# A change to a kernel

A Trainium2 kernel in Tile. Each change is traced through the code before it is run; then its result is given, and at the end why.

## The inputs

The reference program's inputs, by name, type and shape:

~~~text
x: float32 [32, 128, 1024]
ctx_4096: float32 [32, 128, 1024]
mask_Bx1x4096_ff1: float32 [32, 1, 1024]
L0_xattn_W_in: float32 [384, 128]
L0_xattn_b_in: float32 [384]
L0_xattn_W_out: float32 [128, 128]
L0_xattn_b_out: float32 [128]
L1_xattn_W1: float32 [6, 6]
L1_xattn_g1: float32 [6]
L1_xattn_b1: float32 [6]
L1_xattn_W2: float32 [3, 6]
L1_xattn_g2: float32 [3]
L1_xattn_b2: float32 [3]
L1_xattn_W3: float32 [1, 3]
L1_xattn_g3: float32 [1]
L1_xattn_b3: float32 [1]
~~~

## The kernel

This version passes the check below. Parts that the changes do not touch are left out, as marked.

~~~python
# ... lines 1 to 5 stand in the diff
from concourse.masks import make_identity
from concourse._compat import with_exitstack
F32 = mybir.dt.float32
U32 = mybir.dt.uint32
I32 = mybir.dt.int32
BF16 = mybir.dt.bfloat16
AF = mybir.ActivationFunctionType
ALU = mybir.AluOpType
AX = mybir.AxisListType
P = 128
HEADS = 8
CHUNK = 64
KNN = 30
EPS = 1e-5
TINY = 1e-20
NEG = -1e9
# ... lines 22 to 27 stand in the diff
    x_d, ctx_d, mask_d = aps["x"], aps["ctx_4096"], aps["mask_Bx1x4096_ff1"]
    B, C, T = x_d.shape
    assert C == P and T == 1024
    NJ = T // P
    NH = T // 512
    NCH = T // CHUNK
    E = NJ * KNN
    SL = 32
    DH = C // HEADS
    const = ctx.enter_context(tc.tile_pool(name="const", bufs=1))
    dram = ctx.enter_context(tc.tile_pool(name="dram", bufs=1, space=bass.MemoryType.DRAM))
    ident = const.tile([P, P], F32, tag="ident", name="ident")
    make_identity(nc, ident)
    identb = const.tile([P, P], BF16, tag="identb", name="identb")
    nc.vector.tensor_copy(identb, ident)
    hmask = const.tile([P, HEADS], F32, tag="hmask", name="hmask")
    nc.gpsimd.memset(hmask, 1.0)
    nc.gpsimd.affine_select(
        out=hmask, in_=hmask, compare_op=ALU.is_ge, fill=0.0, base=0,
        pattern=[[-DH, HEADS]], channel_multiplier=1,
    )
    nc.gpsimd.affine_select(
        out=hmask, in_=hmask, compare_op=ALU.is_ge, fill=0.0, base=DH - 1,
        pattern=[[DH, HEADS]], channel_multiplier=-1,
    )
    neghalf = const.tile([P, 3], F32, tag="neghalf", name="neghalf")
    nc.vector.memset(neghalf, -0.5)
    avg = const.tile([P, P], F32, tag="avg", name="avg")
    nc.vector.memset(avg, 1.0 / P)
    ones3 = const.tile([P, P], BF16, tag="ones3", name="ones3")
# ... lines 58 to 60 left out
    left = NEG
    for _ in range(3):
        m, e = math.frexp(left)
        piece = math.ldexp(round(m * 256.0), e - 8)
        pieces.append(piece)
        left -= piece
    assert left == 0.0
    neg3 = const.tile([P, 1], F32, tag="neg3", name="neg3")
    nc.gpsimd.memset(neg3, pieces[2])
    for i in (1, 0):
        nc.gpsimd.affine_select(
            out=neg3, in_=neg3, compare_op=ALU.is_ge, fill=pieces[i], base=-1 - i,
            pattern=[[0, 1]], channel_multiplier=1,
        )
    pi = const.tile([P, 4], I32, tag="pi", name="pi")
# ... lines 76 to 78 left out
    pf = const.tile([P, 8], F32, tag="pf", name="pf")
    nc.vector.tensor_copy(pf[:, 0:3], pi[:, 0:3])
    pcol, lo_p, n4c = pf[:, 0:1], pf[:, 3:4], pf[:, 4:5]
    nc.vector.tensor_scalar(pf[:, 5:6], pf[:, 2:3], 24.0, None, ALU.is_lt)
    nc.vector.tensor_scalar_add(lo_p, pf[:, 1:2], 1.0)
    nc.vector.tensor_mul(lo_p, lo_p, pf[:, 5:6])
    nc.vector.tensor_scalar_add(lo_p, lo_p, -1.0)
    nc.vector.tensor_sub(n4c, pcol, pf[:, 2:3])
    nc.vector.tensor_scalar_mul(n4c, n4c, 1.0 / 32.0)
# ... lines 88 to 95 stand in the diff
        out=sel, in_=sel, compare_op=ALU.is_ge, fill=0.0, base=0,
        pattern=[[-32, 4], [-8, 3]], channel_multiplier=1,
    )
    nc.gpsimd.affine_select(
        out=sel, in_=sel, compare_op=ALU.is_ge, fill=0.0, base=7,
        pattern=[[32, 4], [8, 3]], channel_multiplier=-1,
    )
    sel2 = sel.rearrange("p e c -> p (e c)")
    win = const.tile([P, 3 * C], F32, tag="win", name="win")
    nc.sync.dma_start(win, aps["W_inT"])
    wout = const.tile([P, C], F32, tag="wout", name="wout")
    nc.sync.dma_start(wout, aps["W_outT"])
    cols = const.tile([P, 5], F32, tag="cols", name="cols")
    b_in = aps["L0_xattn_b_in"]
    for i in range(3):
        nc.sync.dma_start(cols[:, i : i + 1], b_in[i * C : (i + 1) * C].unsqueeze(1))
    nc.sync.dma_start(cols[:, 3:4], aps["L0_xattn_b_out"].unsqueeze(1))
    nc.vector.tensor_scalar_mul(cols[:, 4:5], cols[:, 0:1], 1.0 / math.sqrt(DH))
    bk, bv, bo, bq = cols[:, 1:2], cols[:, 2:3], cols[:, 3:4], cols[:, 4:5]
    bkm = const.tile([P, HEADS], F32, tag="bkm", name="bkm")
    nc.vector.tensor_scalar(bkm, hmask, bk, None, ALU.mult)
    def spread(name, n):
        t = const.tile([P, n], F32, tag=name, name=name)
# ... lines 119 to 121 left out
        nc.sync.dma_start(t, w.partition_broadcast(P))
# ... lines 123 to 130 left out
    we = const.tile([P, 6, 3], F32, tag="we", name="we")
    nc.vector.tensor_add(we, w1[:, :, 0:3], w1[:, :, 3:6])
    nc.vector.tensor_add(we, we, wm.to_broadcast([P, 6, 3]))
    wef = we.rearrange("p j f -> p (j f)")
    def linear(dst, srcs, w, first):
        nc.scalar.mul(dst, srcs[0], w[:, first : first + 1])
        for i, s in enumerate(srcs[1:], 1):
            nc.vector.scalar_tensor_tensor(
                dst, s, w[:, first + i : first + i + 1], dst, ALU.mult, ALU.add
            )
    def root(pool, dst, v, shape, tag):
        rc = pool.tile(shape, F32, tag=f"{tag}_rc", name=f"{tag}_rc")
        nc.scalar.activation(dst, v, AF.Sqrt)
        nc.vector.reciprocal(rc, dst)
        nc.gpsimd.tensor_mul(rc, rc, v)
        nc.gpsimd.tensor_add(rc, rc, dst)
        nc.gpsimd.tensor_scalar(dst, rc, 0.5, None, ALU.mult)
    x1_d = [dram.tile([P, T], F32, tag=f"x1_{b}", name=f"x1_{b}") for b in range(B)]
    xt_d = [dram.tile([P, T], F32, tag=f"xt_{b}", name=f"xt_{b}") for b in range(B)]
    sph_d = [dram.tile([P, 3 * E], F32, tag=f"sph_{b}", name=f"sph_{b}") for b in range(B)]
    hl_d = [
        [dram.tile([2 * SL, P], BF16, tag=f"hl_{b}_{j}", name=f"hl_{b}_{j}") for j in range(NJ)]
        for b in range(B)
    ]
    nb_d = [
        dram.tile([4, 2 * SL, NJ, 32], BF16, tag=f"nb_{b}", name=f"nb_{b}") for b in range(B)
    ]
    st1 = const.tile([P, 6, B, 6], F32, tag="st1", name="st1")
    PAIRS = ((0, 1), (0, 2), (1, 2))
    with ExitStack() as part:
# ... lines 161 to 170 stand in the diff
            nc.gpsimd.memset(v, 0.0)
            vxs.append(v)
            for name, rows in (("mb3", mb3s), ("nx3", nx3s)):
# ... lines 174 to 221 stand in the diff
                for c in range(8):
                    t0 = (g * 8 + c) * CHUNK
                    for d in range(2):
                        nc.tensor.matmul(
                            ps[d * CHUNK : (d + 1) * CHUNK, c, :, :],
                            cx[:, t0 : t0 + CHUNK],
                            win[:, 2 * C : 3 * C].rearrange(
                                "p (a e f) -> p a e f", e=2, f=DH
                            )[:, :, d, :],
                            start=True,
                            stop=True,
                        )
                for d in range(2):
# ... lines 235 to 241 stand in the diff
            nc.tensor.matmul(ps, win[:, 0:C], cx[:, sl], start=True, stop=True)
            nc.scalar.activation(qT, ps, AF.Identity, bias=bq, scale=1.0 / math.sqrt(DH))
            kx = p2.tile([P, HEADS, 512], F32, tag="kx", name=f"kx_{b}_{h}")
            ps = ps_1.tile([P, 512], F32, tag="ps1", name=f"ps_k_{b}_{h}")
            nc.tensor.matmul(ps, win[:, C : 2 * C], cx[:, sl], start=True, stop=True)
            for i in range(HEADS):
                nc.scalar.activation(
                    kx[:, i, :], ps, AF.Identity,
                    bias=bkm[:, i : i + 1], scale=hmask[:, i : i + 1],
                )
            proj[b, h] = (qT, kx)
        def scores(s):
            b, h, pr = s // NJ, s % NJ // 4, s % 4
            qT, kx = proj[b, h]
            sc = ps_sc.tile([P, HEADS, CHUNK], F32, tag="sc", name=f"sc_{s}")
            for e in range(2):
                te = pr * P + e * CHUNK
                tg = h * 512 + te
                dst = sc[e * CHUNK : (e + 1) * CHUNK, :, :]
                nc.tensor.matmul(
                    dst, qT[:, te : te + CHUNK], kx[:, :, te : te + CHUNK],
                    start=True, stop=False,
                )
                nc.tensor.matmul(
                    dst,
                    ones3[:, 0:CHUNK],
                    mb3s[b % 2][:, tg : tg + CHUNK]
                    .unsqueeze(1)
                    .to_broadcast([P, HEADS, CHUNK]),
                    start=False,
                    stop=True,
                )
            pairs[s] = sc
        def exponents(s):
            sc = pairs[s]
            mx = p2.tile([P, HEADS], F32, tag="mx", name=f"mx_{s}")
            nc.vector.tensor_reduce(mx, sc, AX.X, ALU.max, negate=True)
            pr_t = p2.tile([P, HEADS, CHUNK], F32, tag="pr", name=f"pr_{s}")
            sm = p2.tile([P, HEADS, 1], F32, tag="sm", name=f"sm_{s}")
            for i in range(HEADS):
                nc.scalar.activation(
                    pr_t[:, i, :], sc[:, i, :], AF.Exp, bias=mx[:, i : i + 1],
# ... lines 284 to 306 stand in the diff
                        vxs[b % 2][:, ch, hp, :, :],
                        pts[:, hp, e * CHUNK : (e + 1) * CHUNK],
# ... lines 309 to 330 stand in the diff
        def norm1(b):
            mv = p2.tile([P, 2], F32, tag="lnmv", name=f"lnmv_{b}")
# ... lines 333 to 340 stand in the diff
            nc.vector.reciprocal(rc, sd)
            nc.gpsimd.tensor_mul(rc, rc, mv[:, 1:2])
# ... lines 343 to 355 stand in the diff
                for c in range(4):
                    t0 = (g * 4 + c) * P
                    nc.tensor.transpose(px[:, c, :], r[:, t0 : t0 + P], ident)
                nc.scalar.copy(xt[:, g * 512 : (g + 1) * 512], px.rearrange("p a b -> p (a b)"))
# ... lines 360 to 367 stand in the diff
                nc.tensor.matmul(
# ... lines 369 to 375 stand in the diff
        def eight(s, i):
            ds, top, idx = near[s]
            sl = slice(i * 8, (i + 1) * 8)
            nc.vector.max(top[:, sl], ds)
# ... lines 380 to 401 stand in the diff
            for e in range(4):
                nc.sync.dma_start(
                    lb[e * 32 : (e + 1) * 32, :],
                    d[SL + e * 8 : SL + (e + 1) * 8, :]
# ... lines 406 to 419 stand in the diff
                pg = ps_g.tile([P, 512], F32, tag="g", name=f"ps_g_{s}_{r}")
                for i in range(3):
                    for e in range(4):
                        nc.tensor.matmul(
                            pg[e * 32 : (e + 1) * 32, :],
                            tp[:, i, :],
                            oh[:, e * 1024 + r * 512 : e * 1024 + (r + 1) * 512],
                            start=(i == 0),
                            stop=(i == 2),
                        )
                pgs.append(pg)
            near[s] = (lb, pgs)
# ... lines 432 to 438 stand in the diff
                    lb[:, r * 512 : (r + 1) * 512], lo_p, pg, ALU.is_equal, ALU.mult,
                )
                for k in range(r * 4, r * 4 + 4):
                    nc.tensor.matmul(
                        pr.rearrange("p (e k) c -> p k e c", k=8)[:, k],
                        mk[:, k, :],
                        sel2,
# ... lines 446 to 483 stand in the diff
            G.tensor_scalar(sph[:, 0, :], rc[:, 0, :], 0.5, None, ALU.mult)
            G.tensor_scalar(ax[:, 0, :], rc[:, 1, :], 0.5, None, ALU.mult)
# ... lines 486 to 511 stand in the diff
            for i, (u, v) in enumerate(PAIRS):
                s = p1.tile([P, E], F32, tag=f"h_s{i}", name=f"h_s{i}_{b}")
                G.tensor_add(s, sph[:, u, :], sph[:, v, :])
                sums.append(s)
            yield
            for c in range(3):
                V.bn_stats(st1[:, c, b, :], sph[:, c, :])
            yield
# ... lines 520 to 593 stand in the diff
        nc.scalar.activation(
            dst, src, AF.Identity, bias=s[:, i : i + 1], scale=a[:, i : i + 1]
        )
        nc.vector.scalar_tensor_tensor(dst, dst, SLOPE, dst, ALU.mult, ALU.max)
    with ExitStack() as part:
        q1 = part.enter_context(tc.tile_pool(name="q1", bufs=1))
        q2 = part.enter_context(tc.tile_pool(name="q2", bufs=2))
        ps_q = part.enter_context(tc.tile_pool(name="ps_q", bufs=2, space=bass.MemoryType.PSUM))
        S = q1.tile([P, B, 3, E], F32, tag="S", name="S")
        for b in range(B):
            nc.sync.dma_start(S[:, b, :, :].rearrange("p c e -> p (c e)"), sph_d[b])
        def moments(layer, n, stats):
            name = f"bn{layer}"
            t = lambda tag, m: q1.tile([P, m], F32, tag=f"{name}{tag}", name=f"{name}{tag}")
            mv = q1.tile([P, n, 2], F32, tag=f"{name}mv", name=f"{name}mv")
            for i in range(n):
                nc.vector.bn_aggr(mv[:, i, :], stats[:, i, :, :])
            m, v, vs = t("m", n), t("v", n), t("vs", n)
            pm = ps_q.tile([P, n], F32, tag="psq", name=f"{name}pm")
            nc.vector.tensor_copy(v, mv[:, :, 0])
# ... lines 614 to 617 left out
            nc.vector.tensor_add(v, v, mv[:, :, 1])
# ... lines 619 to 622 left out
        def norm(layer, n, m, v):
# ... lines 624 to 628 left out
            sd = q1.tile([P, n], F32, tag=f"{name}sd", name=f"{name}sd")
# ... lines 630 to 682 left out
        a2, s2 = norm(1, 3, *moments(1, 3, st2))
# ... lines 684 to 694 left out
    r1 = ctx.enter_context(tc.tile_pool(name="r1", bufs=1))
    r2 = ctx.enter_context(tc.tile_pool(name="r2", bufs=2))
    r3 = ctx.enter_context(tc.tile_pool(name="r3", bufs=3))
    ps_s = ctx.enter_context(tc.tile_pool(name="ps_s", bufs=3, space=bass.MemoryType.PSUM))
# ... lines 699 to 714 left out
    def weights(b):
        hi = r2.tile([P, NJ, 32], BF16, tag="hi", name=f"hi_{b}")
        co = r2.tile([P, NJ, 32], BF16, tag="co", name=f"co_{b}")
        for a in range(4):
            rows = slice(a * 32, (a + 1) * 32)
# ... lines 720 to 725 left out
        m = r2.tile([P, NJ, 1], F32, tag="am", name=f"am_{b}")
# ... lines 727 to 733 left out
        at = r2.tile([P, NJ, 32], F32, tag="at", name=f"at_{b}")
# ... lines 735 to 743 left out
    built, held, sums = {}, {}, {}
    def build(t):
        b, j = t // NJ, t % NJ
        if j == 0:
            held[b] = weights(b)
        hi, co, ap = held[b]
        h32 = r3.tile([P, 1, 32, 32], BF16, tag="h32", name=f"h32_{t}")
        nc.scalar.copy(h32[:, 0], hi[:, j, :].unsqueeze(2).to_broadcast([P, 32, 32]))
        oh = r3.tile([P, 32, 4, 32], BF16, tag="oh", name=f"oh3_{t}")
        nc.vector.tensor_tensor(
            oh.rearrange("p g a i -> p a g i"),
            h32.to_broadcast([P, 4, 32, 32]),
            ihi.to_broadcast([P, 4, 32, 32]),
            ALU.is_equal,
        )
        yield
        eq = r2.tile([P, 32, 32], BF16, tag="eq", name=f"eq_{t}")
        nc.vector.tensor_tensor(
            eq, co[:, j : j + 1, :].to_broadcast([P, 32, 32]), ilo, ALU.is_equal
        )
        bm = r3.tile([P, 3, 32, 32], BF16, tag="bm", name=f"bm_{t}")
        for i in range(3):
            nc.vector.tensor_mul(
                bm[:, i], eq, ap[:, i, j : j + 1, :].to_broadcast([P, 32, 32])
            )
        built[t] = (oh, bm)
    def load1(b):
        xb = r2.tile([P, T], F32, tag="x1", name=f"x1r_{b}")
        nc.sync.dma_start(xb, x1_d[b])
# ... lines 773 to 798 stand in the diff
        nc.vector.tensor_add(xs, xs, acc.rearrange("p c g a -> p c a g"))
        if h == NH - 1:
            nc.sync.dma_start(out[b], xb)
    loaded = {0: load1(0)}
    NT = B * NJ
# ... lines 804 to 848 stand in the diff
    import concourse.tile as _tile
    from concourse import mybir as _mybir
    from concourse.bass_utils import run_bass_kernel_spmd as _run
    given = {k: _np.asarray(v) for k, v in inputs.items()}
    given["W_inT"] = given.pop("L0_xattn_W_in").T
    given["W_outT"] = given.pop("L0_xattn_W_out").T
    nc = _bacc.Bacc("TRN2", target_bir_lowering=False, num_devices=1)
    arrays, aps = {}, {}
    for name, a in given.items():
        a = _np.ascontiguousarray(a)
        arrays[f"in_{name}_dram"] = a
        aps[name] = nc.dram_tensor(
# ... lines 861 to 867 left out
~~~

## The check

Each version is built for the chip and then run in the instruction-level simulator with its race detector on. The run must end, and the outputs must be finite and agree with the reference within bounds. A version can fail by a data race, a semaphore race, a deadlock, NaN or inf, wrong values, a read of memory that it has not written, or a refusal by the build. The simulator fills memory that was never written with NaN and refuses most reads of bytes that still belong to an earlier tile. Tile gives a tile its slot at its first write; tiles of one tag take their slots in the order in which the code first writes them, while other ready work may be reordered; a deadlock over slots is found when the kernel is built.

## Change 1, to the kernel above

~~~diff
--- before.py
+++ after.py
@@ -1,5 +1,5 @@
 import math
-from contextlib import ExitStack
+from contextlib import ExitStack, contextmanager
 import concourse.bass as bass
 import concourse.tile as tile
 from concourse import mybir
@@ -22,6 +22,26 @@
 SLOPE = 0.2
 GONE = -3.0e38
 PI = math.pi
+@contextmanager
+def written_order(tc):
+    block = tc.nc.cur_bb
+    traced = block.bb.instructions
+    last = traced[-1]
+    yield
+    assert tc.nc.cur_bb is block
+    start = next(k for k in reversed(range(len(traced))) if traced[k] is last) + 1
+    before = {}
+    for i in traced[start:]:
+        if i.engine in before:
+            tc.add_manual_dep(
+                i,
+                before[i.engine].name,
+                mybir.DependencyInfo(
+                    mybir.DependencyClass.NoSync, mybir.DependencyReason.DATA
+                ),
+                reason="written order",
+            )
+        before[i.engine] = i
 @with_exitstack
 def kernel_body(ctx: ExitStack, tc: tile.TileContext, aps: dict, out: bass.AP):
     nc = tc.nc
@@ -88,8 +108,10 @@
     after0, after1 = pf[:, 6:7], pf[:, 7:8]
     nc.vector.tensor_scalar(after0, pcol, 1.0, None, ALU.is_ge)
     nc.vector.tensor_scalar(after1, pcol, 2.0, None, ALU.is_ge)
-    self2 = const.tile([P, 2], BF16, tag="self2", name="self2")
-    nc.vector.tensor_copy(self2, pcol.to_broadcast([P, 2]))
+    own2 = const.tile([P, NJ, 2, 2], BF16, tag="own2", name="own2")
+    nc.vector.tensor_copy(own2[:, :, 0, :], pcol.unsqueeze(2).to_broadcast([P, NJ, 2]))
+    for j in range(NJ):
+        nc.vector.memset(own2[:, j, 1, :], float(j))
     sel = const.tile([P, 4, 3], F32, tag="sel", name="sel")
     nc.gpsimd.memset(sel, 1.0)
     nc.gpsimd.affine_select(
@@ -161,10 +183,10 @@
         p1 = part.enter_context(tc.tile_pool(name="p1", bufs=1))
         p2 = part.enter_context(tc.tile_pool(name="p2", bufs=2))
         p3 = part.enter_context(tc.tile_pool(name="p3", bufs=3))
-        ps_pd = part.enter_context(tc.tile_pool(name="ps_pd", bufs=1, space=bass.MemoryType.PSUM))
+        ps_pd = part.enter_context(tc.tile_pool(name="ps_pd", bufs=2, space=bass.MemoryType.PSUM))
         ps_sc = part.enter_context(tc.tile_pool(name="ps_sc", bufs=1, space=bass.MemoryType.PSUM))
         ps_g = part.enter_context(tc.tile_pool(name="ps_g", bufs=2, space=bass.MemoryType.PSUM))
-        ps_1 = part.enter_context(tc.tile_pool(name="ps_1", bufs=3, space=bass.MemoryType.PSUM))
+        ps_1 = part.enter_context(tc.tile_pool(name="ps_1", bufs=2, space=bass.MemoryType.PSUM))
         vxs, mb3s, nx3s = [], [], []
         for i in range(2):
             v = p1.tile([P, NCH, 4, 2, DH], F32, tag=f"vx{i}", name=f"vx{i}")
@@ -174,48 +196,61 @@
                 m = p1.tile([P, T], BF16, tag=f"{name}{i}", name=f"{name}{i}")
                 nc.gpsimd.memset(m, 0.0)
                 rows.append(m)
-        def load(b):
-            cx = p2.tile([P, T], F32, tag="cx", name=f"cx_{b}", bufs=3)
+        def load_ctx(b):
+            cx = p2.tile([P, T], F32, tag="cx", name=f"cx_{b}")
             nc.sync.dma_start(cx, ctx_d[b])
+            per[b] = dict(cx=cx)
+        def load_mask(b):
+            mb = p2.tile([P, T], F32, tag="mb", name=f"mb_{b}")
+            nc.sync.dma_start(mb, mask_d[b, 0].partition_broadcast(P))
+            per[b].update(mb=mb)
+        def load_rest(b):
             xb = p2.tile([P, T], F32, tag="xb", name=f"xb_{b}")
             nc.sync.dma_start(xb, x_d[b])
-            mb = p2.tile([P, T], F32, tag="mb", name=f"mb_{b}")
-            nc.sync.dma_start(mb, mask_d[b, 0].partition_broadcast(P))
-            return cx, xb, mb
-        def prepare(b, cx):
+            per[b].update(xb=xb)
+        def squares(b):
+            cx = per[b]["cx"]
             sq = p1.tile([P, T], F32, tag="sq", name=f"sq_{b}")
             nc.scalar.activation(sq, cx, AF.Square)
-            nx3 = nx3s[b % 2]
             nf = p1.tile([3, T], F32, tag="nf", name=f"nf_{b}")
-            nt = p1.tile([3, T], F32, tag="sq", name=f"nt_{b}")
             for h in range(NH):
                 sl = slice(h * 512, (h + 1) * 512)
                 pn = ps_1.tile([3, 512], F32, tag="ps1", name=f"ps_n_{b}_{h}")
                 nc.tensor.matmul(pn, neghalf, sq[:, sl], start=True, stop=True)
                 nc.scalar.copy(nf[:, sl], pn)
-            for after in (after0, after1):
-                nc.gpsimd.tensor_copy(nx3[0:3, :], nf)
-                nc.gpsimd.tensor_scalar(nt, nx3[0:3, :], after[0:3, :], None, ALU.mult)
-                nc.gpsimd.tensor_sub(nf, nf, nt)
-            nc.gpsimd.tensor_copy(nx3[0:3, :], nf)
             pc = ps_1.tile([P, NJ, 4], F32, tag="ps1", name=f"ps_c_{b}")
             for j in range(NJ):
                 nc.tensor.transpose(pc[:, j, 0:3], cx[0:3, j * P : (j + 1) * P], ident[0:3, 0:3])
             tf = p2.tile([P, 3, NJ], F32, tag="tf", name=f"tf_{b}")
             nc.scalar.copy(tf, pc[:, :, 0:3].rearrange("p j c -> p c j"))
+            per[b].update(nf=nf, tf=tf)
+        def split_squares(b, turn):
+            nx3, nf = nx3s[b % 2], per[b]["nf"]
+            if turn < 2:
+                after = (after0, after1)[turn]
+                nt = p1.tile([3, T], F32, tag="nt", name=f"nt_{b}_{turn}")
+                nc.gpsimd.tensor_copy(nx3[0:3, :], nf)
+                nc.gpsimd.tensor_scalar(nt, nx3[0:3, :], after[0:3, :], None, ALU.mult)
+                nc.gpsimd.tensor_sub(nf, nf, nt)
+            else:
+                nc.gpsimd.tensor_copy(nx3[0:3, :], nf)
+        def split_channels(b):
             tp = p2.tile([P, 3, 32], BF16, tag="tp", name=f"tp_{b}", bufs=3)
+            tf = per[b]["tf"]
             nc.gpsimd.memset(tp, 0.0)
             for i in range(3):
                 dst = tp[:, i, 0:24].rearrange("p (c j) -> p c j", c=3)
                 nc.gpsimd.tensor_copy(dst, tf)
                 if i < 2:
                     nc.gpsimd.tensor_sub(tf, tf, dst)
-            return nx3, tp
+            rel = p2.tile([P, 3, E], F32, tag="rel", name=f"rel_{b}")
+            per[b].update(tp=tp, rel=rel)
+        def mask_bias(b):
+            nc.gpsimd.tensor_scalar(
+                mb3s[b % 2][0:3, :], per[b]["mb"][0:3, :], 0.0, neg3[0:3, :], ALU.is_le, ALU.mult
+            )
         def values(b):
-            cx, xb, mb = per[b][0]
-            nc.gpsimd.tensor_scalar(
-                mb3s[b % 2][0:3, :], mb[0:3, :], 0.0, neg3[0:3, :], ALU.is_le, ALU.mult
-            )
+            cx = per[b]["cx"]
             vx = vxs[b % 2]
             for g in range(NCH // 8):
                 ps = ps_1.tile([P, 8, 4, DH], F32, tag="ps1", name=f"ps_v_{b}_{g}")
@@ -235,7 +270,7 @@
                     rows = slice(d * CHUNK, (d + 1) * CHUNK)
                     nc.scalar.copy(vx[rows, g * 8 : g * 8 + 8, :, d, :], ps[rows])
         def project(b, h):
-            cx = per[b][0][0]
+            cx = per[b]["cx"]
             sl = slice(h * 512, (h + 1) * 512)
             qT = p2.tile([P, 512], F32, tag="qT", name=f"qT_{b}_{h}")
             ps = ps_1.tile([P, 512], F32, tag="ps1", name=f"ps_q_{b}_{h}")
@@ -284,23 +319,29 @@
                     accum_out=sm[:, i, :],
                 )
             pairs[s] = (pr_t, sm)
-        def attend(s):
-            b, h, pr = s // NJ, s % NJ // 4, s % 4
-            pr_t, sm = pairs.pop(s)
+        def normalize(s):
+            pr_t, sm = pairs[s]
             nc.vector.reciprocal(sm, sm)
             nc.gpsimd.tensor_mul(pr_t, pr_t, sm.to_broadcast([P, HEADS, CHUNK]))
-            flat = pr_t.rearrange("p h k -> p (h k)")
+        def turned(s):
+            flat = pairs[s][0].rearrange("p h k -> p (h k)")
             pt = ps_1.tile([P, 4, P], F32, tag="ps1", name=f"ps_pt_{s}")
             for hp in range(4):
                 nc.tensor.transpose(pt[:, hp, :], flat[:, hp * P : (hp + 1) * P], ident)
+            pairs[s] = pt
+        def turned_copy(s):
             pts = p2.tile([P, 4, P], F32, tag="pts", name=f"pts_{s}")
-            nc.scalar.copy(pts, pt)
+            nc.scalar.copy(pts, pairs[s])
+            pairs[s] = pts
+        def attend(s):
+            b, h, pr = s // NJ, s % NJ // 4, s % 4
+            pts = pairs.pop(s)
             if pr == 0:
-                outs[b, h] = ps_1.tile([P, 512], F32, tag="ot", name=f"ps_ot_{b}_{h}", bufs=1)
-            ot = outs[b, h]
+                outs[b, h] = p2.tile([P, 512], F32, tag="ots", name=f"ots_{b}_{h}")
+            ot = ps_1.tile([P, P], F32, tag="ps1", name=f"ps_ot_{s}")
             for e in range(2):
                 ch = (h * 512 + pr * P) // CHUNK + e
-                o0 = pr * P + e * CHUNK
+                o0 = e * CHUNK
                 for hp in range(4):
                     nc.tensor.matmul(
                         ot[hp * 32 : (hp + 1) * 32, o0 : o0 + CHUNK],
@@ -309,22 +350,23 @@
                         start=True,
                         stop=True,
                     )
-            if pr == 3:
-                ots = p2.tile([P, 512], F32, tag="ots", name=f"ots_{b}_{h}", bufs=1)
-                nc.scalar.activation(ots, outs.pop((b, h)), AF.Identity, bias=bv)
-                y = ps_1.tile([P, 512], F32, tag="ps1", name=f"ps_y_{b}_{h}")
-                nc.tensor.matmul(y, wout, ots, start=True, stop=True)
-                outs[b, h] = y
+            nc.scalar.activation(
+                outs[b, h][:, pr * P : (pr + 1) * P], ot, AF.Identity, bias=bv
+            )
+        def attended(b, h):
+            y = ps_1.tile([P, 512], F32, tag="ps1", name=f"ps_y_{b}_{h}")
+            nc.tensor.matmul(y, wout, outs.pop((b, h)), start=True, stop=True)
+            ys = p2.tile([P, 512], F32, tag="ys", name=f"ys_{b}_{h}", bufs=1)
+            nc.scalar.activation(ys, y, AF.Identity, bias=bo)
+            outs[b, h] = ys
         def residual(b, h):
-            cx, xb, mb = per[b][0]
+            xb, mb = per[b]["xb"], per[b]["mb"]
             sl = slice(h * 512, (h + 1) * 512)
-            ym = p2.tile([P, 512], F32, tag="ym", name=f"ym_{b}_{h}", bufs=1)
-            nc.vector.scalar_tensor_tensor(
-                ym, outs.pop((b, h)), bo, mb[:, sl], ALU.add, ALU.mult
-            )
-            nc.gpsimd.tensor_add(xb[:, sl], xb[:, sl], ym)
+            ys = outs.pop((b, h))
+            nc.gpsimd.tensor_mul(ys, ys, mb[:, sl])
+            nc.gpsimd.tensor_add(xb[:, sl], xb[:, sl], ys)
         def moments1(b, h):
-            xb = per[b][0][1]
+            xb = per[b]["xb"]
             if h == 0:
                 norms[b] = p2.tile([P, NH, 6], F32, tag="lnst", name=f"lnst_{b}")
             nc.vector.bn_stats(norms[b][:, h, :], xb[:, h * 512 : (h + 1) * 512])
@@ -333,8 +375,10 @@
             nc.vector.bn_aggr(mv, norms[b])
             sd = p2.tile([P, 1], F32, tag="lnsd", name=f"lnsd_{b}")
             nc.gpsimd.tensor_scalar(mv[:, 1:2], mv[:, 1:2], EPS, None, ALU.add)
+            norms[b] = (mv, sd)
+        def norm_root(b):
+            mv, sd = norms[b]
             nc.scalar.activation(sd, mv[:, 1:2], AF.Sqrt)
-            norms[b] = (mv, sd)
         def norm2(b):
             mv, sd = norms[b]
             rc = p2.tile([P, 1], F32, tag="lnrc", name=f"lnrc_{b}")
@@ -343,13 +387,16 @@
             nc.gpsimd.tensor_add(rc, rc, sd)
             nc.gpsimd.tensor_scalar(sd, rc, 0.5, None, ALU.mult)
         def norm3(b):
+            mv, sd = norms[b]
+            nc.vector.reciprocal(sd, sd)
+            nc.gpsimd.tensor_scalar(mv[:, 0:1], mv[:, 0:1], sd, -1.0, ALU.mult, ALU.mult)
+        def norm4(b):
             mv, sd = norms.pop(b)
-            nc.vector.reciprocal(sd, sd)
-            r = per[b][0][1]
-            nc.gpsimd.tensor_scalar(r, r, mv[:, 0:1], sd, ALU.subtract, ALU.mult)
+            r = per[b]["xb"]
+            nc.scalar.activation(r, r, AF.Identity, bias=mv[:, 0:1], scale=sd)
             nc.sync.dma_start(x1_d[b], r)
         def transposed(b):
-            r = per[b][0][1]
+            r = per[b]["xb"]
             xt = p2.tile([P, T], F32, tag="xt", name=f"xt_{b}", bufs=1)
             for g in range(NJ // 4):
                 px = ps_1.tile([P, 4, C], F32, tag="ps1", name=f"ps_x_{b}_{g}")
@@ -360,8 +407,8 @@
             nc.sync.dma_start(xt_d[b], xt)
         def distances(s):
             b, j = s // NJ, s % NJ
-            cx, nx3 = per[b][0][0], per[b][1]
-            ds = p3.tile([P, T], F32, tag="ds", name=f"ds_{s}")
+            cx, nx3 = per[b]["cx"], nx3s[b % 2]
+            pds = []
             for h in range(NH):
                 pd = ps_pd.tile([P, 512], F32, tag="pd", name=f"pd_{s}_{h}")
                 sl = slice(h * 512, (h + 1) * 512)
@@ -369,7 +416,12 @@
                     pd, cx[:, j * P : (j + 1) * P], cx[:, sl], start=True, stop=False
                 )
                 nc.tensor.matmul(pd, ones3, nx3[:, sl], start=False, stop=True)
-                nc.scalar.copy(ds[:, sl], pd)
+                pds.append(pd)
+            near[s] = pds
+        def distances_copy(s):
+            ds = p3.tile([P, T], F32, tag="ds", name=f"ds_{s}")
+            for h, pd in enumerate(near[s]):
+                nc.scalar.copy(ds[:, h * 512 : (h + 1) * 512], pd)
             top = p3.tile([P, SL], F32, tag="top", name=f"top_{s}")
             idx = p3.tile([P, SL], U32, tag="idx", name=f"idx_{s}")
             near[s] = (ds, top, idx)
@@ -380,22 +432,29 @@
             nc.vector.max_index(idx[:, sl], top[:, sl], ds)
             if i < 3:
                 nc.vector.match_replace(ds, top[:, sl], ds, GONE)
-        def spread_indices(s):
-            b, j = s // NJ, s % NJ
+        def split_indices(s):
             idx = near[s][2]
             hu = ps_1.tile([P, 2, SL], U32, tag="ps1", name=f"hu_{s}")
             nc.vector.tensor_scalar(hu[:, 0, :], idx, P - 1, None, ALU.bitwise_and)
             nc.vector.tensor_scalar(hu[:, 1, :], idx, 7, None, ALU.logical_shift_right)
+            near[s] = hu
+        def turn_indices(s):
             hl = p3.tile([P, 2, SL], BF16, tag="hl", name=f"hl_{s}")
-            nc.scalar.copy(hl, hu)
-            nc.scalar.copy(hl[:, 0, KNN:SL], self2)
-            nc.gpsimd.memset(hl[:, 1, KNN:SL], float(j))
+            nc.scalar.copy(hl, near[s])
+            nc.scalar.copy(hl[:, :, KNN:SL], own2[:, s % NJ])
             pt = ps_1.tile([2 * SL, P], BF16, tag="ps1", name=f"ps_hl_{s}")
             nc.tensor.transpose(pt, hl.rearrange("p a s -> p (a s)"), identb)
+            near[s] = pt
+        def spread_indices(s):
+            b, j = s // NJ, s % NJ
             ht = p3.tile([2 * SL, P], BF16, tag="ht", name=f"ht_{s}")
-            nc.scalar.copy(ht, pt)
+            nc.scalar.copy(ht, near[s])
             d = hl_d[b][j]
             nc.sync.dma_start(d, ht)
+            nc.sync.dma_start(
+                nb_d[b].rearrange("a s j g -> s a j g")[:, :, j, :],
+                ht.rearrange("s (a g) -> s a g", a=4),
+            )
             hb = p2.tile([P, SL * P], BF16, tag="hb", name=f"hb_{s}", bufs=3)
             nc.sync.dma_start(hb, d[0:SL, :].rearrange("s n -> (s n)").partition_broadcast(P))
             lb = p3.tile([P, 8 * P], BF16, tag="lb", name=f"lb_{s}", bufs=2)
@@ -406,14 +465,10 @@
                     .rearrange("s n -> (s n)")
                     .partition_broadcast(32),
                 )
-            nc.sync.dma_start(
-                nb_d[b].rearrange("a s j g -> s a j g")[:, :, j, :],
-                ht.rearrange("s (a g) -> s a g", a=4),
-            )
             near[s] = (hb, lb)
         def onehot(s):
             oh, lb = near[s]
-            tp = per[s // NJ][2]
+            tp = per[s // NJ]["tp"]
             nc.vector.tensor_scalar(oh, oh, pcol, None, ALU.is_equal)
             pgs = []
             for r in range(2):
@@ -432,7 +487,7 @@
         def masked(s):
             lb, pgs = near[s]
             mk = p2.tile([P, 8, P], F32, tag="mk", name=f"mk_{s}")
-            pr = ps_1.tile([P, SL, 3], F32, tag="ps1", name=f"ps_r_{s}")
+            pr = ps_1.tile([P, SL, 3], F32, tag="psr", name=f"ps_r_{s}", bufs=1)
             for r, pg in enumerate(pgs):
                 nc.vector.scalar_tensor_tensor(
                     mk[:, r * 4 : r * 4 + 4, :].rearrange("p k n -> p (k n)"),
@@ -446,38 +501,44 @@
                         start=True,
                         stop=True,
                     )
-            own = p2.tile([P, 1, 3], F32, tag="own", name=f"own_{s}")
-            nc.scalar.copy(own, pr[:, KNN : KNN + 1, :])
-            near[s] = (pr, own)
+            near[s] = pr
+        def found(s):
+            got = p2.tile([P, SL, 3], F32, tag="got", name=f"got_{s}")
+            nc.scalar.copy(got, near[s])
+            near[s] = got
         def relative(s):
             b, j = s // NJ, s % NJ
-            pr, own = near.pop(s)
-            nc.vector.tensor_sub(
-                per[b][3][:, :, j * KNN : (j + 1) * KNN].rearrange("p c k -> p k c"),
-                pr[:, 0:KNN, :],
-                own.to_broadcast([P, KNN, 3]),
+            got = near.pop(s)
+            nc.gpsimd.tensor_sub(
+                per[b]["rel"][:, :, j * KNN : (j + 1) * KNN].rearrange("p c k -> p k c"),
+                got[:, 0:KNN, :],
+                got[:, KNN : KNN + 1, :].to_broadcast([P, KNN, 3]),
             )
         def features(b):
-            rel = per[b][3]
+            rel = per[b]["rel"]
             ft = lambda tag: p1.tile([P, 2, E], F32, tag=f"f_{tag}", name=f"f_{tag}_{b}")
             half = lambda tag: p1.tile([P, E], F32, tag=f"h_{tag}", name=f"h_{tag}_{b}")
             V, G = nc.vector, nc.gpsimd
             sph = p2.tile([P, 3, E], F32, tag="sph", name=f"sph_{b}")
             sqr = p1.tile([P, 3, E], F32, tag="f_sqr", name=f"f_sqr_{b}")
             nc.scalar.activation(sqr, rel, AF.Square)
+            ax, fy, ay = ft("ax"), ft("fy"), ft("ay")
+            nc.scalar.activation(ax[:, 1, :], rel[:, 0, :], AF.Abs)
+            nc.scalar.copy(fy[:, 0, :], rel[:, 2, :])
+            nc.scalar.copy(fy[:, 1, :], rel[:, 1, :])
+            nc.scalar.activation(ay, fy, AF.Abs)
             s2 = ft("s2")
             G.tensor_add(s2[:, 1, :], sqr[:, 0, :], sqr[:, 1, :])
             G.tensor_add(s2[:, 0, :], s2[:, 1, :], sqr[:, 2, :])
             vv, rr = ft("vv"), ft("rr")
             G.tensor_scalar(vv, s2, TINY, None, ALU.max)
+            yield
+            left = half("left")
             nc.scalar.activation(rr, vv, AF.Sqrt)
+            G.tensor_scalar(left, rel[:, 0, :], 0.0, None, ALU.is_lt)
+            G.tensor_scalar(s2, s2, TINY, None, ALU.is_ge)
+            yield
             rc = ft("sw")
-            ax, fy, ay = ft("ax"), ft("fy"), ft("ay")
-            nc.scalar.activation(ax[:, 1, :], rel[:, 0, :], AF.Abs)
-            nc.scalar.copy(fy[:, 0, :], rel[:, 2, :])
-            nc.scalar.copy(fy[:, 1, :], rel[:, 1, :])
-            nc.scalar.activation(ay, fy, AF.Abs)
-            yield
             V.reciprocal(rc, rr)
             G.tensor_mul(rc, rc, vv)
             G.tensor_add(rc, rc, rr)
@@ -486,26 +547,27 @@
             yield
             big, t, swap = ft("vv"), ft("rr"), ft("sw")
             V.scalar_tensor_tensor(big, ay, 1e-30, ax, ALU.max, ALU.max)
+            V.reciprocal(big, big)
             V.tensor_tensor(t, ay, ax, ALU.min)
-            yield
-            V.reciprocal(big, big)
             G.tensor_mul(t, t, big)
-            nc.scalar.activation(t, t, AF.Arctan)
             G.tensor_sub(swap, ay, ax)
             G.tensor_scalar(swap, swap, 0.0, None, ALU.is_gt)
+            G.tensor_scalar(fy, fy, 0.0, 2.0, ALU.is_ge, ALU.mult)
+            yield
+            nc.scalar.activation(t, t, AF.Arctan)
+            G.tensor_scalar(fy, fy, -1.0, None, ALU.add)
+            yield
             turn = ft("ax")
             G.tensor_scalar(turn, t, -2.0, PI / 2, ALU.mult, ALU.add)
             G.tensor_mul(turn, turn, swap)
             G.tensor_add(t, t, turn)
-            left, back = half("left"), half("back")
-            G.tensor_scalar(left, rel[:, 0, :], 0.0, None, ALU.is_lt)
+            yield
+            back = half("back")
             G.tensor_scalar(back, t[:, 1, :], -2.0, PI, ALU.mult, ALU.add)
             G.tensor_mul(back, back, left)
             G.tensor_add(t[:, 1, :], t[:, 1, :], back)
-            G.tensor_scalar(fy, fy, 0.0, 2.0, ALU.is_ge, ALU.mult)
-            G.tensor_scalar(fy, fy, -1.0, None, ALU.add)
             G.tensor_mul(t, t, fy)
-            G.tensor_scalar(s2, s2, TINY, None, ALU.is_ge)
+            yield
             G.tensor_mul(sph[:, 1:3, :], t, s2)
             nc.sync.dma_start(sph_d[b], sph.rearrange("p c e -> p (c e)"))
             sums = []
@@ -520,74 +582,99 @@
             for i, s in enumerate(sums):
                 V.bn_stats(st1[:, 3 + i, b, :], s)
         per, proj, pairs, outs, norms, near, feats = {}, {}, {}, {}, {}, {}, {}
-        def begin(b):
-            loaded = load(b)
-            nx3, tp = prepare(b, loaded[0])
-            rel = p2.tile([P, 3, E], F32, tag="rel", name=f"rel_{b}")
-            per[b] = (loaded, nx3, tp, rel)
         extras = {}
-        def plan(step, place, f, *args):
-            extras.setdefault((step, place), []).append((f, args))
+        def plan(step, f, *args):
+            extras.setdefault(step, []).append((f, args))
         def turn(b):
+            if b not in feats:
+                feats[b] = features(b)
             next(feats[b], None)
-        def start_features(b):
-            feats[b] = features(b)
-            next(feats[b])
         S = B * NJ
         for b in range(B):
             t0 = b * NJ
             if b > 0:
-                plan(t0 - 4, 0, begin, b)
-                plan(t0 - 3, 4, values, b)
-                plan(t0 - 2, 4, project, b, 0)
-            plan(t0 + 2, 4, project, b, 1)
+                plan(t0 - 6, load_ctx, b)
+                plan(t0 - 5, load_mask, b)
+                plan(t0 - 1, load_rest, b)
+                plan(t0 - 5, squares, b)
+                plan(t0 - 4, split_squares, b, 0)
+                plan(t0 - 3, split_squares, b, 1)
+                plan(t0 - 2, split_squares, b, 2)
+                plan(t0 - 2, split_channels, b)
+                plan(t0 - 2, mask_bias, b)
+                plan(t0 - 3, values, b)
+                plan(t0 - 2, project, b, 0)
+            plan(t0 + 2, project, b, 1)
             for h in range(NH):
                 done = t0 + 4 * h + 4
-                plan(done, 2, residual, b, h)
-                plan(done, 4, moments1, b, h)
-            plan(t0 + 9, 2, norm1, b)
-            plan(t0 + 10, 0, norm2, b)
-            plan(t0 + 10, 4, norm3, b)
-            plan(t0 + 11, 3, transposed, b)
-            plan(t0 + 9, 4, start_features, b)
-            for step, place in ((11, 2), (12, 2), (12, 3), (14, 2), (15, 2)):
-                plan(t0 + step, place, turn, b)
-        begin(0)
-        values(0)
-        project(0, 0)
-        scores(0)
-        distances(0)
-        for s in range(S + NJ + 1):
-            def extra(place):
-                for f, args in extras.pop((s, place), []):
-                    f(*args)
-            extra(0)
-            if s < S:
+                plan(done, attended, b, h)
+                plan(done + 1, residual, b, h)
+                plan(done + 2, moments1, b, h)
+            plan(t0 + 10, norm1, b)
+            plan(t0 + 11, norm_root, b)
+            plan(t0 + 12, norm2, b)
+            plan(t0 + 13, norm3, b)
+            plan(t0 + 13, norm4, b)
+            plan(t0 + 14, transposed, b)
+            for i in range(10):
+                plan(t0 + 11 + i, turn, b)
+        def step(s):
+            now = 0 <= s < S
+            past = lambda lag: 0 <= s - lag < S
+            if now:
                 exponents(s)
-            if 2 <= s < S + 2:
+            if past(1):
+                turn_indices(s - 1)
+            if now:
+                eight(s, 0)
+            if s + 1 < S:
+                distances(s + 1)
+            if past(1):
+                spread_indices(s - 1)
+                turned(s - 1)
+            if s + 1 < S:
+                distances_copy(s + 1)
+            if past(1):
+                turned_copy(s - 1)
+            if past(3):
+                found(s - 3)
+            if past(2):
                 onehot(s - 2)
-            if s < S:
-                eight(s, 0)
-            extra(1)
-            if 2 <= s < S + 2:
+            if past(1):
+                attend(s - 1)
+            if now:
+                eight(s, 1)
+            if s + 1 < S and s >= 0:
+                scores(s + 1)
+            if past(2):
                 masked(s - 2)
-            if s < S:
-                eight(s, 1)
-            extra(2)
-            if s < S:
-                attend(s)
-                if s + 1 < S:
-                    distances(s + 1)
+            if now:
+                normalize(s)
                 eight(s, 2)
-            extra(3)
-            if 2 <= s < S + 2:
-                relative(s - 2)
-            if s + 1 < S:
-                scores(s + 1)
-            if s < S:
+            if past(3):
+                relative(s - 3)
+            for f, args in extras.pop(s, []):
+                f(*args)
+            if now:
                 eight(s, 3)
-                spread_indices(s)
-            extra(4)
+                split_indices(s)
+        with written_order(tc):
+            load_ctx(0)
+            load_mask(0)
+            load_rest(0)
+            squares(0)
+            for i in range(3):
+                split_squares(0, i)
+            split_channels(0)
+            mask_bias(0)
+            values(0)
+            project(0, 0)
+            scores(0)
+            distances(0)
+            distances_copy(0)
+            for s in range(S + 21 - NJ):
+                step(s)
+            assert not extras, extras.keys()
     epool = ctx.enter_context(tc.tile_pool(name="epool", bufs=1))
     Z = epool.tile([P, B, E], F32, tag="Z", name="Z")
     def lrelu(dst, src, a, s, i):
@@ -773,26 +860,28 @@
         xt = r2.tile([P, NJ, C], F32, tag="xt", name=f"xtr_{b}")
         nc.sync.dma_start(xt.rearrange("p j c -> p (j c)"), xt_d[b])
         xh = r2.tile([P, 3, NJ, C], BF16, tag="xh", name=f"xh_{b}")
-        xr = r1.tile([P, NJ, C], F32, tag="xr", name=f"xr_{b}")
-        nc.scalar.copy(xh[:, 0], xt)
-        nc.gpsimd.tensor_sub(xr, xt, xh[:, 0])
-        nc.scalar.copy(xh[:, 1], xr)
-        nc.gpsimd.tensor_sub(xr, xr, xh[:, 1])
-        nc.scalar.copy(xh[:, 2], xr)
-        return xb, xt, xh
+        for i in range(3):
+            nc.scalar.copy(xh[:, i], xt)
+            if i < 2:
+                nc.gpsimd.tensor_sub(xt, xt, xh[:, i])
+        return xb, xh
     def product(b, h):
-        xb, xt, xh = loaded[b]
-        am, al = sums.pop((b, h))
+        xh = loaded[b][1]
+        al = sums.pop((b, h)).rearrange("p n i (l a) -> p i l n a", a=4)
         acc = ps_a.tile([P, 4, 32, 4], F32, tag="acc", name=f"acc_{b}_{h}")
-        flat = acc.rearrange("p c g a -> p (c g) a")
-        of = lambda t: t.rearrange("p n (l a) -> p l n a", a=4)
-        for l in range(8):
-            nc.tensor.matmul(flat, xt[:, l, :], of(am)[:, l], start=(l == 0), stop=False)
-            for i in range(3):
-                nc.tensor.matmul(
-                    flat, xh[:, i, l, :], of(al)[:, l], start=False, stop=(l == 7 and i == 2)
-                )
-        return acc
+        terms = [(l, i, k) for l in range(NJ) for i in range(3) for k in range(3)]
+        for n, (l, i, k) in enumerate(terms):
+            nc.tensor.matmul(
+                acc.rearrange("p c g a -> p (c g) a"),
+                xh[:, k, l, :],
+                al[:, i, l],
+                start=(n == 0),
+                stop=(n == len(terms) - 1),
+            )
+            if n == len(terms) - 1:
+                closing.append((b, h, acc))
+            elif n % 5 == 4:
+                yield
     def finish(b, h, acc):
         xb = loaded[b][0]
         xs = xb[:, h * 512 : (h + 1) * 512].rearrange("p (c a g) -> p c a g", c=4, a=4)
@@ -804,45 +893,48 @@
     for t in range(2):
         for _ in build(t):
             pass
-    closing = None
-    for t in range(NT + 1):
-        if t < NT:
-            b, j = t // NJ, t % NJ
-            h, c = j // 4, j % 4
-            if c == 0:
-                sums[b, h] = (
-                    r2.tile([P, P, 32], F32, tag="am", name=f"am_{b}_{h}"),
-                    r2.tile([P, P, 32], BF16, tag="al", name=f"al_{b}_{h}"),
+    closing = []
+    adding = iter(())
+    for t in range(NT):
+        b, j = t // NJ, t % NJ
+        h, c = j // 4, j % 4
+        if c == 0:
+            if t > 0:
+                for _ in adding:
+                    pass
+                adding = product((t - 1) // NJ, (t - 1) % NJ // 4)
+            sums[b, h] = r2.tile([P, P, 3, 32], BF16, tag="al", name=f"al_{b}_{h}")
+        if j == 4 and b + 1 < B:
+            loaded[b + 1] = load1(b + 1)
+        al = sums[b, h]
+        oh, bm = built.pop(t)
+        coming = build(t + 2) if t + 2 < NT else iter(())
+        for u in range(4):
+            ps = ps_s.tile([P, 8, P], F32, tag="pss", name=f"pss_{t}_{u}")
+            for g in range(8):
+                nc.tensor.matmul(
+                    ps[:, g, 0:96],
+                    oh[:, u * 8 + g].rearrange("p a i -> p (a i)"),
+                    bm[:, :, :, u * 8 + g].rearrange("p i q -> p (i q)"),
+                    start=True,
+                    stop=True,
                 )
-            if j == 4 and b + 1 < B:
-                loaded[b + 1] = load1(b + 1)
-            am, al = sums[b, h]
-            oh, bm = built.pop(t)
-            coming = build(t + 2) if t + 2 < NT else iter(())
-            for u in range(4):
-                ps = ps_s.tile([P, 8, P], F32, tag="pss", name=f"pss_{t}_{u}")
-                for g in range(8):
-                    nc.tensor.matmul(
-                        ps[:, g, 0:96],
-                        oh[:, u * 8 + g].rearrange("p a i -> p (a i)"),
-                        bm[:, :, :, u * 8 + g].rearrange("p i q -> p (i q)"),
-                        start=True,
-                        stop=True,
-                    )
-                if u % 2 == 0:
-                    next(coming, None)
-                rows = slice(c * 32 + u * 8, c * 32 + u * 8 + 8)
-                nc.scalar.copy(am[:, rows, :], ps[:, :, 0:32])
-                nc.scalar.copy(al[:, rows, :], ps[:, :, 64:96])
-                nc.vector.tensor_add(am[:, rows, :], am[:, rows, :], ps[:, :, 32:64])
-        if closing is not None:
-            finish(*closing)
-            closing = None
-        if t % 4 == 0 and t > 0:
-            pb, ph = (t - 1) // NJ, (t - 1) % NJ // 4
-            closing = (pb, ph, product(pb, ph))
-    if closing is not None:
-        finish(*closing)
+                if g % 8 == 7:
+                    next(adding, None)
+            if u % 2 == 0:
+                next(coming, None)
+            rows = slice(c * 32 + u * 8, c * 32 + u * 8 + 8)
+            nc.scalar.copy(
+                al[:, rows].rearrange("p n i q -> p n (i q)"), ps[:, :, 0:96]
+            )
+        while closing:
+            finish(*closing.pop())
+    for _ in adding:
+        pass
+    for _ in product(B - 1, NH - 1):
+        pass
+    while closing:
+        finish(*closing.pop())
 def kernel(**inputs):
     import numpy as _np
     import concourse.bacc as _bacc
~~~

### Trace

1. The diff in order:
- `written_order`: a NoSync edge from each instruction to its predecessor on the same engine.
- `self2` becomes `own2` [P,8,2,2] BF16.
- PSUM: `ps_pd` 1→2, `ps_1` 3→2.
- Loads: split four ways, `cx` bufs 3→2, `nt` gets its own tag.
- Attention: split into `normalize`/`turned`/`turned_copy`/`attend`/`attended`, with `ot` now [P,P] in `ps1`.
- `residual` moves to GpSimd, and `norm4` becomes a ScalarE affine.
- Distances and indices are split into stages; `psr` is a new tag with bufs=1, `got` is new, and `relative` runs on GpSimd.
- `features` is re-cut; `plan`/`step` form a new pipeline.
- Last part: `am` is dropped, `al` becomes [P,P,3,32] BF16, and `product` is a 72-term generator.

2. PSUM banks. `pd` 2, `sc` 1, `g` 2, `ps1` 2, `psr` 1: 8 of 8. Every `ps1` tile is at most 2 KiB ([P,8,4,16] F32 is 2048 B). It fits. In the last part `pss` keeps its shape and `acc` keeps one bank.

3. SBUF in bytes per partition, first part.
- p1: vx 16384, mb3/nx3 8192, sq/nf/nt 12288, seven `f_` tiles of 1920 = 13440, f_sqr 2880, five `h_` 4800. Sum 57984.
- p2: cx/xb/mb 24576, tf/tp 768, rel 5760, qT 4096, kx 32768, mx/pr/sm 4224, pts 4096, ots 4096, ys 2048, ln tiles 320, xt 4096, hb 24576, mk 8192, got 768, sph 5760. Sum 126144.
- p3: 12288 + 384 + 384 + 384 + 768 + 4096 = 18304.
- Total 202432. The visible const tiles come to about 4 KB plus `st1` and the `spread` tiles, some of which are left out. The Trainium skill's SBUF page gives about 208 KiB usable, 212992 B. That leaves about 10,400 B for const, and the visible const parts, `st1` included, take most of it. The change itself adds under 3 KiB.
- Last part: `am` 32768 + `al` 16384 becomes `al` 2×24576 = 49152, the same, and `xr` goes away.

4. Does the written order deadlock over `ps1`? An edge to the predecessor is safe if every slot's old readers are traced before its new first write. Step s has: `hu(s-1)` live on entry; `turn_indices` copies it, then transposes into `ps_hl` (2 live at most); `spread_indices` reads `ps_hl`; `turned` writes `ps_pt`; `turned_copy` reads it; `attend` writes and reads `ot`; the extras open short tiles; then `split_indices(s)` writes `hu(s)`. Two slots suffice on every trip.

5. Other single and double tags.
- `sc` bufs=1: `exponents(s)` precedes `scores(s + 1)`.
- `pd` bufs=2: both halves written, then `distances_copy` reads both before the next `distances`.
- `psr` bufs=1: `found(s - 3)` precedes `masked(s - 2)`.
- `g`: two written in `onehot`, both read in `masked` of the same step.
- `pr`: `pr_t(s)` and `pr_t(s-1)` live, and (s-2) was last read at step s-1.
- `lb` bufs=2: (s-1) is loaded while (s-2) waits for `masked`; (s-3) was read a step earlier.
- `ds`, `hb`: at most two live of three.

6. Batch tags, with t0=8b. `cx(b)` is last read by `distances(t0+7)` at step t0+6; `cx(b+2)` loads at t0+10, so two slots hold. `mb(b)` is last read by `residual` at t0+9, reloaded at t0+11. `xb(b)` is last read at t0+14, reloaded at t0+15. `kx`: `project(b,0)` at t0-2 comes after `scores` of half (b-1,0) ended at t0-6; `project(b,1)` at t0+2 comes after half (b-1,1) ended at t0-2.

7. Are producers in front of consumers? `nx3` is finished at t0-2, `distances(t0)` runs at t0-1. `mask_bias` t0-2, `scores(t0)` t0-1. `values` t0-3, first `attend` t0+1. `split_channels` t0-2, `onehot(t0)` t0+2. `attended(b,1)` at t0+8 follows `attend(t0+7)` in that step. `moments1(b,1)` and `norm1` share t0+10, with `moments1` planned first. `relative(t0+7)` is at t0+10, the first feature turn at t0+11. The last trip is S+12 and the last turn is (S-8)+20 = S+12, so `assert not extras` holds.

8. Feature turns: nine yields, ten segments, ten turns. Batch b and b+1 overlap at t0+19 and t0+20. Segments 9 and 10 of b read `sph` (bufs 2) and `h_s*`; segments 1 and 2 of b+1 write `f_sqr`, ax, fy, ay, s2, vv, rr, left. b's `s2` and `t` (tag rr) end in segment 8, `left` in segment 7. No crossing. Inside one batch, `big` reuses vv after segment 3, and `turn` reuses ax after `swap` in segment 4. `is_ge` on `s2` comes after `vv` took its value.

9. Values. `own2[:, j]` is [P,2,2], row 0 the partition and row 1 j, both exact in BF16 and matching `hl[:, :, 30:32]`. `norm3` forms -mean·rstd and `norm4` gives x·rstd - mean·rstd, the old result. `ys` has `bo` added and is then multiplied by the mask. `ots` applies `bv` by quarters. The three-turn split of `nf` is unchanged.

10. Engine legality. The PSUM page of the Trainium skill bars GpSimd from PSUM. `relative` reads `got`, which `found` copied to SBUF; `residual` reads `ys`, an SBUF copy. `hu` is a 4-byte VectorE write. `ot` has one start/stop matmul per quadrant and column block, so a cleared bit harms no open sum.

11. Last part. `al` gets the three pieces from columns i*32+q. Is BF16 exact there? Each cell sums one-hot hits for distinct neighbours, so one BF16 piece arrives unless the two own slots carry weight. The weight lines are left out, but nonzero weights there would already have added a spurious term in the passing code. `xh[:, k]` times `al[:, i]` over 8·3·3 = 72 terms replaces the FP32 product plus the small terms. `al[:, i, l]` is [P,128,4], 512 columns.

12. The generator yields at n=4,9,…,69: 14 yields, 15 `next` calls to finish, with 16 available over four t. It closes at t=4k+3, `finish` runs at that trip's end, and the next `acc` opens after. `al(k)` takes the slot of `al(k-2)` after `for _ in adding` drained it. The tail runs `product(B - 1, NH - 1)`. `load1(b+1)` at j=4 comes after batch b-1 was finished.

13. Could a NoSync edge erase a true same-engine wait? VectorE needs that wait between dependent instructions. The edge is added by `add_manual_dep`, beside the tracked dependencies; how the two merge is not on the printed lines. Likewise `traced[k] is last` assumes stable objects. Neither shows a fault.

14. Weighing: no lifetime, order, space or value fault was found. The riskiest new access is the two-slot `ps1` with `hu(s)` held across steps. It is closed by `nc.scalar.copy(hl, near[s])` standing before the transpose into `ps_hl`. The remaining risk is the helper's edges and the const total. The forecast is a pass.

Verdict before the run: it passes the check (chance of passing: 84 in 100).

### Result

The version passed the check. It also gave the right result on a Trainium2 chip.

## Why change 1 passed

A near version deadlocked:

~~~text
DeadlockException: Deadlock detected!
Tile xb_2_2304 (needed by I-2305, InstDMACopy from kernel.py::205) is waiting for a slot of tag 'xb' of pool 'p2' (bufs=2); all of that tag's slots are held by xb_0_570, xb_1_1193.
If the tiles on a line above must be live at the same time, raise bufs= for their tag or give some of them another tag.
  line 952, in kernel: with _tile.TileContext(nc) as tc:
~~~

From that version to this one:

~~~diff
--- before.py
+++ after.py
@@ -201,10 +201,12 @@
             nc.sync.dma_start(cx, ctx_d[b])
             per[b] = dict(cx=cx)
+        def load_mask(b):
+            mb = p2.tile([P, T], F32, tag="mb", name=f"mb_{b}")
+            nc.sync.dma_start(mb, mask_d[b, 0].partition_broadcast(P))
+            per[b].update(mb=mb)
         def load_rest(b):
             xb = p2.tile([P, T], F32, tag="xb", name=f"xb_{b}")
             nc.sync.dma_start(xb, x_d[b])
-            mb = p2.tile([P, T], F32, tag="mb", name=f"mb_{b}")
-            nc.sync.dma_start(mb, mask_d[b, 0].partition_broadcast(P))
-            per[b].update(xb=xb, mb=mb)
+            per[b].update(xb=xb)
         def squares(b):
             cx = per[b]["cx"]
@@ -593,5 +595,6 @@
             if b > 0:
                 plan(t0 - 6, load_ctx, b)
-                plan(t0 - 4, load_rest, b)
+                plan(t0 - 5, load_mask, b)
+                plan(t0 - 1, load_rest, b)
                 plan(t0 - 5, squares, b)
                 plan(t0 - 4, split_squares, b, 0)
@@ -658,4 +661,5 @@
         with written_order(tc):
             load_ctx(0)
+            load_mask(0)
             load_rest(0)
             squares(0)
~~~

Tag `xb` has two slots, so `load_rest(2)` needs the slot of `xb_0`. Batch 0 still uses that tile in `norm4` at step 13, where ScalarE rewrites it and `nc.sync.dma_start(x1_d[b], r)` stores it. `transposed` reads it last at step 14. With `plan(t0 - 1, load_rest, b)` and t0=16 the load of `xb_2` stands at step 15, after all of these. The margin is one step.

The near version had `plan(t0 - 4, load_rest, b)`, which is step 12. Its message says `xb_2_2304` waits while `xb_0_570` and `xb_1_1193` hold both slots. `written_order` ties each instruction to its predecessor on the same engine. The `x1_d` store of `xb_0` is on the same `nc.sync` queue and is written later, so it stands behind the load that waits for it. That closes a cycle. The message names the tiles; that this store closes the cycle is likely, read from the code.

The mask tile was split off and could load early. `residual(b, 1)` ends its use at t0+9, and `load_mask(b + 2)` comes at t0+11.

The deciding rule comes from the code and the message: under a fixed order, the load that reuses a slot must be written after those of the slot's last users that stand on its own queue or depend on work behind it.

The trace in hindsight. The forecast was right. Step 6 decided it: "`xb(b)` is last read at t0+14, reloaded at t0+15" recounts correctly, as 16-1=15, and so do its `cx` and `mb` counts. Step 14 named two-slot `ps1` as the riskiest place, while the near run broke on `xb`.

Step 1 is false in "split four ways": the one `load` became three functions, `load_ctx`, `load_mask` and `load_rest`.

The result settles the open doubts of step 13 (edge merging and `traced[k] is last`), of step 3 (the const total) and of step 11 (values resting on left-out weight lines), for this check and for the reported chip run.

To carry over. When a change pins each engine to its written order and schedules loads ahead, check for each reused tag that the load is written after the last compute and the last store of the tile whose slot it takes.
